# Deep-and-cross ranking model with embedding gather, MLP and sigmoid output

A Trainium2 kernel in raw Bass, and a series of changes to it. Each change is traced through the code, then its result is given.

The kernel scores 2048 rows in 16 tiles of 128: it gathers 26 embeddings per row into `x_raw`, transposes them on the tensor engine and runs three dense layers, with the three cross-layer vectors and the first 1664 entries of `out_w` appended as four extra columns of `w1`. Each fp32 operand of these layers is split into a float32r high part (scalar engine) and a low part (vector engine), and three matmul passes accumulate their products in PSUM. Weights arrive through the `stage` ring on the sync queue during the first tile and then stay resident, while the slots of `stage` that hold `h1`, `h2` and `h3` are reused for activations. The feature blocks of a tile are handled in `NG` groups that alternate between two `x_bank` banks, and layers 2 and 3 of a tile run inside the steps of later tiles or, where none are left, after the last step. Explicit counting semaphores order every engine and DMA; the cross layers and the sigmoid are finished once at the end from `dots`, `consts` and `h3_dots`.

## The reference

~~~python
import numpy as np
import jax
import jax.numpy as jnp
def _softmax(x, axis=-1):
    return jax.nn.softmax(x, axis=axis)
def _gelu(x):
    return jax.nn.gelu(x, approximate=True)
def _silu(x):
    return jax.nn.silu(x)
def _sigmoid(x):
    return jax.nn.sigmoid(x)
def _layernorm(x, axis=-1, eps=1e-05):
    m = jnp.mean(x, axis=axis, keepdims=True)
    v = jnp.var(x, axis=axis, keepdims=True)
    return (x - m) / jnp.sqrt(v + eps)
def _scatter_add(tgt, idx, src, axis=0):
    return tgt.at[idx].add(src)
def _segment_sum(src, seg, n):
    return jax.ops.segment_sum(src, seg, n)
kernel_name = 'mk_rec_standalone_d1_rec_r8_72999e'
def setup_inputs(seed: int=0):
    np.random.seed(seed)
    _w = jnp.asarray
    def _rec_inputs():
        import jax
        import jax.numpy as jnp
        _rk = jax.random.key(seed)
        r_ids = jnp.stack([jax.random.randint(jax.random.fold_in(jax.random.fold_in(_rk, 1), 0), (2048,), 449, 999945, jnp.int32), jax.random.randint(jax.random.fold_in(jax.random.fold_in(_rk, 1), 1), (2048,), 18, 999839, jnp.int32), jax.random.randint(jax.random.fold_in(jax.random.fold_in(_rk, 1), 2), (2048,), 611, 999903, jnp.int32), jax.random.randint(jax.random.fold_in(jax.random.fold_in(_rk, 1), 3), (2048,), 200, 999716, jnp.int32), jax.random.randint(jax.random.fold_in(jax.random.fold_in(_rk, 1), 4), (2048,), 1, 999701, jnp.int32), jax.random.randint(jax.random.fold_in(jax.random.fold_in(_rk, 1), 5), (2048,), 64, 999919, jnp.int32), jax.random.randint(jax.random.fold_in(jax.random.fold_in(_rk, 1), 6), (2048,), 28, 999409, jnp.int32), jax.random.randint(jax.random.fold_in(jax.random.fold_in(_rk, 1), 7), (2048,), 49, 999881, jnp.int32), jax.random.randint(jax.random.fold_in(jax.random.fold_in(_rk, 1), 8), (2048,), 81, 999921, jnp.int32), jax.random.randint(jax.random.fold_in(jax.random.fold_in(_rk, 1), 9), (2048,), 341, 999959, jnp.int32), jax.random.randint(jax.random.fold_in(jax.random.fold_in(_rk, 1), 10), (2048,), 145, 999885, jnp.int32), jax.random.randint(jax.random.fold_in(jax.random.fold_in(_rk, 1), 11), (2048,), 1564, 999830, jnp.int32), jax.random.randint(jax.random.fold_in(jax.random.fold_in(_rk, 1), 12), (2048,), 427, 999549, jnp.int32), jax.random.randint(jax.random.fold_in(jax.random.fold_in(_rk, 1), 13), (2048,), 331, 999050, jnp.int32), jax.random.randint(jax.random.fold_in(jax.random.fold_in(_rk, 1), 14), (2048,), 3, 999906, jnp.int32), jax.random.randint(jax.random.fold_in(jax.random.fold_in(_rk, 1), 15), (2048,), 62, 999689, jnp.int32), jax.random.randint(jax.random.fold_in(jax.random.fold_in(_rk, 1), 16), (2048,), 30, 999653, jnp.int32), jax.random.randint(jax.random.fold_in(jax.random.fold_in(_rk, 1), 17), (2048,), 574, 999883, jnp.int32), jax.random.randint(jax.random.fold_in(jax.random.fold_in(_rk, 1), 18), (2048,), 275, 999449, jnp.int32), jax.random.randint(jax.random.fold_in(jax.random.fold_in(_rk, 1), 19), (2048,), 6, 999437, jnp.int32), jax.random.randint(jax.random.fold_in(jax.random.fold_in(_rk, 1), 20), (2048,), 171, 999767, jnp.int32), jax.random.randint(jax.random.fold_in(jax.random.fold_in(_rk, 1), 21), (2048,), 782, 999991, jnp.int32), jax.random.randint(jax.random.fold_in(jax.random.fold_in(_rk, 1), 22), (2048,), 11, 999726, jnp.int32), jax.random.randint(jax.random.fold_in(jax.random.fold_in(_rk, 1), 23), (2048,), 276, 999500, jnp.int32), jax.random.randint(jax.random.fold_in(jax.random.fold_in(_rk, 1), 24), (2048,), 29, 999909, jnp.int32), jax.random.randint(jax.random.fold_in(jax.random.fold_in(_rk, 1), 25), (2048,), 42, 124982, jnp.int32)], axis=1)
        return r_ids
    r_ids = _rec_inputs()
    def _L0_rec_setup():
        import jax, jax.numpy as jnp
        import numpy as np
        B, F, E, H = (512, 26, 64, 125000)
        D = F * E
        key = jax.random.key(seed)
        ks = jax.random.split(key, 12)
        s = 0.02
        return {'ids': jax.random.randint(ks[0], (B, F), 0, H), 'emb': jax.random.normal(ks[1], (H, E), jnp.float32) * s, 'cross_w': jax.random.normal(ks[2], (3, D), jnp.float32) * s, 'cross_b': jnp.zeros((3, D), jnp.float32), 'w1': jax.random.normal(ks[3], (D, 1024), jnp.float32) * s, 'b1': jnp.zeros((1024,), jnp.float32), 'w2': jax.random.normal(ks[4], (1024, 512), jnp.float32) * s, 'b2': jnp.zeros((512,), jnp.float32), 'w3': jax.random.normal(ks[5], (512, 256), jnp.float32) * s, 'b3': jnp.zeros((256,), jnp.float32), 'out_w': jax.random.normal(ks[6], (D + 256, 1), jnp.float32) * s, 'out_b': jnp.zeros((), jnp.float32)}
    _L0_rec_all = _L0_rec_setup()
    _L0_rec_in = {k: v for k, v in _L0_rec_all.items() if k in ('emb', 'cross_w', 'cross_b', 'w1', 'b1', 'w2', 'b2', 'w3', 'b3', 'out_w', 'out_b')}
    del _L0_rec_all
    return {'r_ids': r_ids, 'L0_rec_emb': _L0_rec_in['emb'], 'L0_rec_cross_w': _L0_rec_in['cross_w'], 'L0_rec_cross_b': _L0_rec_in['cross_b'], 'L0_rec_w1': _L0_rec_in['w1'], 'L0_rec_b1': _L0_rec_in['b1'], 'L0_rec_w2': _L0_rec_in['w2'], 'L0_rec_b2': _L0_rec_in['b2'], 'L0_rec_w3': _L0_rec_in['w3'], 'L0_rec_b3': _L0_rec_in['b3'], 'L0_rec_out_w': _L0_rec_in['out_w'], 'L0_rec_out_b': _L0_rec_in['out_b']}
def reference(r_ids, L0_rec_emb, L0_rec_cross_w, L0_rec_cross_b, L0_rec_w1, L0_rec_b1, L0_rec_w2, L0_rec_b2, L0_rec_w3, L0_rec_b3, L0_rec_out_w, L0_rec_out_b):
    import jax
    import jax.numpy as jnp
    def _L0_rec_ref(ids, emb, cross_w, cross_b, w1, b1, w2, b2, w3, b3, out_w, out_b):
        import jax, jax.numpy as jnp
        import numpy as np
        B, F, E, H = (512, 26, 64, 125000)
        D = F * E
        x0 = emb[ids].reshape(ids.shape[0], -1)
        x = x0
        for i in range(cross_w.shape[0]):
            s = x @ cross_w[i]
            x = x0 * s[:, None] + cross_b[i] + x
        h = jax.nn.relu(x0 @ w1 + b1)
        h = jax.nn.relu(h @ w2 + b2)
        h = jax.nn.relu(h @ w3 + b3)
        logit = jnp.concatenate([x, h], axis=1) @ out_w + out_b
        return jax.nn.sigmoid(logit)
    y = _L0_rec_ref(r_ids, L0_rec_emb, L0_rec_cross_w, L0_rec_cross_b, L0_rec_w1, L0_rec_b1, L0_rec_w2, L0_rec_b2, L0_rec_w3, L0_rec_b3, L0_rec_out_w, L0_rec_out_b)
    return y
_drawn_inputs = setup_inputs
def setup_inputs(seed=0):
    import zlib
    import numpy as np
    out = dict(_drawn_inputs(seed))
    spreads = {'L0_rec_cross_b': (0.0, 0.8),
     'L0_rec_b1': (0.0, 0.8),
     'L0_rec_b2': (0.0, 0.8),
     'L0_rec_b3': (0.0, 0.494)}
    factors = {'L0_rec_emb': 8.0,
     'L0_rec_cross_w': 8.0,
     'L0_rec_w1': 8.0,
     'L0_rec_w2': 8.0,
     'L0_rec_w3': 8.0}
    for name, (base, spread) in spreads.items():
        noise = np.random.default_rng([zlib.crc32(name.encode()), seed]).standard_normal(out[name].shape)
        drawn = base * np.exp(spread * noise) if base else spread * noise
        out[name] = jnp.asarray(drawn.astype(out[name].dtype))
    for name, factor in factors.items():
        out[name] = (out[name] * factor).astype(out[name].dtype)
    return out
~~~

## The kernel

This version passes the check below.

~~~python
import concourse.bass as bass
from concourse import mybir
from contextlib import ExitStack
def dcn_ranker_kernel(nc, r_ids, emb, cross_w, cross_b, w1, b1, w2, b2, w3, b3, out_w, out_b, out):
    F32 = mybir.dt.float32
    F32R = mybir.dt.float32r
    I32 = mybir.dt.int32
    ALU = mybir.AluOpType
    ACT = mybir.ActivationFunctionType
    P = 128
    B, F = r_ids.shape
    H, E = emb.shape
    D = F * E
    N1, N2, N3 = w1.shape[1], w2.shape[1], w3.shape[1]
    CROSS = cross_w.shape[0]
    TILES = B // P
    K1, K2, K3 = D // P, N1 // P, N2 // P
    VECS = CROSS + 1
    W1C = N1 + VECS
    FPK = P // E
    GK = 4
    GROUPS = [list(range(k, min(k + GK, K1))) for k in range(0, K1, GK)]
    NG = len(GROUPS)
    NF = [len(g) * FPK for g in GROUPS]
    F0 = [g[0] * FPK for g in GROUPS]
    cut = -(-W1C // 3)
    cut += cut % 2
    PIECES = [(0, cut), (cut, W1C - (W1C - cut) // 2), (W1C - (W1C - cut) // 2, W1C)]
    assert all((b - a) % 2 == 0 and 256 <= b - a <= 512 for a, b in PIECES)
    HB = N1 // P // 2
    assert N1 % P == 0 and N2 == 4 * P and N3 <= 512 and NG % 2 == 0 and HB * P <= 512
    STAGE = N1
    W2K, W3K = STAGE // N2, STAGE // N3
    LOADS = [("w1", k, 1) for k in range(K1)]
    LOADS += [("w2", k, W2K) for k in range(0, K2, W2K)]
    LOADS += [("w3", k, W3K) for k in range(0, K3, W3K)]
    SLOTS = 4
    W1_SPLIT, W2_SPLIT, W3_SPLIT = K1, K1 + K2 // W2K, len(LOADS)
    ctx = ExitStack()
    with ctx:
        def sb(name, shape, dt=F32):
            return ctx.enter_context(nc.sbuf_tensor(name, shape, dt))
        def pb(name):
            return ctx.enter_context(nc.psum_tensor(name, [P, 512], F32))
        def sem(name):
            return ctx.enter_context(nc.semaphore(name))
        w1_hi, w1_lo = sb("w1_hi", [P, K1, W1C], F32R), sb("w1_lo", [P, K1, W1C], F32R)
        w2_hi, w2_lo = sb("w2_hi", [P, K2, N2], F32R), sb("w2_lo", [P, K2, N2], F32R)
        w3_hi, w3_lo = sb("w3_hi", [P, K3, N3], F32R), sb("w3_lo", [P, K3, N3], F32R)
        stage = sb("stage", [P, SLOTS, STAGE])
        h1, h2, h3 = stage[:, 2, :], stage[:, 3, 0:N2], stage[:, 3, N2:N2 + N3]
        b1_rows, b2_rows, b3_rows = sb("b1_rows", [P, N1]), sb("b2_rows", [P, N2]), sb("b3_rows", [P, N3])
        out_w_rows = sb("out_w_rows", [P, N3])
        out_b_rows = sb("out_b_rows", [P, 1])
        x_raw = sb("x_raw", [P, D])
        xT_hi, xT_lo = sb("xT_hi", [P, K1, P], F32R), sb("xT_lo", [P, K1, P], F32R)
        h1T_hi, h1T_lo = sb("h1T_hi", [P, K2, P], F32R), sb("h1T_lo", [P, K2, P], F32R)
        h2T_hi, h2T_lo = sb("h2T_hi", [P, K3, P], F32R), sb("h2T_lo", [P, K3, P], F32R)
        ids = sb("ids", [P, TILES * F], I32)
        idx = sb("idx", [P, TILES * F], I32)
        tile_idx = sb("tile_idx", [P, F], I32)
        assert D - 2 * TILES * F >= NF[0] * E
        clamped, wrap = x_raw[:, D - TILES * F:D], x_raw[:, D - 2 * TILES * F:D - TILES * F]
        VR = (2 * CROSS + 1) * K1
        vec_rows = sb("vec_rows", [VR, P])
        vec_cols = sb("vec_cols", [P, VR])
        identity = sb("identity", [P, P])
        ones = sb("ones", [P, P])
        bias_sums = sb("bias_sums", [P, CROSS, K1])
        products = sb("products", [P, K1])
        partials = sb("partials", [P, CROSS])
        consts = sb("consts", [P, CROSS])
        dots = sb("dots", [P, TILES, VECS])
        h3_dots = sb("h3_dots", [P, TILES])
        scale = sb("scale", [P, TILES])
        term = sb("term", [P, TILES])
        logits = sb("logits", [P, TILES])
        result = sb("result", [P, TILES])
        table = sb("table", [P, 1])
        l1_bank = [pb(f"l1_bank{i}") for i in range(3)]
        l23_bank = pb("l23_bank")
        x_bank = [pb(f"x_bank{i}") for i in range(2)]
        h_bank = [pb(f"h_bank{i}") for i in range(2)]
        ids_loaded = sem("ids_loaded")
        vecs_loaded = sem("vecs_loaded")
        rows_loaded = sem("rows_loaded")
        stage_loaded = [sem(f"stage_loaded{i}") for i in range(SLOTS)]
        hi_split = sem("hi_split")
        weights_split = sem("weights_split")
        identity_set = sem("identity_set")
        ones_set = sem("ones_set")
        vecs_transposed = sem("vecs_transposed")
        vec_cols_ready = sem("vec_cols_ready")
        cross_hi_ready = sem("cross_hi_ready")
        cross_ready = sem("cross_ready")
        partials_ready = sem("partials_ready")
        consts_summed = sem("consts_summed")
        gathered = [sem(f"gathered{g}") for g in range(NG)]
        gather_begun = sem("gather_begun")
        idx_ready = sem("idx_ready")
        x_transposed = sem("x_transposed")
        xT_hi_ready = sem("xT_hi_ready")
        xT_ready = sem("xT_ready")
        l1_done = sem("l1_done")
        h1_ready = sem("h1_ready")
        h1_transposed = sem("h1_transposed")
        h1T_hi_ready = sem("h1T_hi_ready")
        h1T_ready = sem("h1T_ready")
        l2_done = sem("l2_done")
        h2_ready = sem("h2_ready")
        h2_transposed = sem("h2_transposed")
        h2T_hi_ready = sem("h2T_hi_ready")
        h2T_ready = sem("h2T_ready")
        l3_done = sem("l3_done")
        h3_ready = sem("h3_ready")
        h3_read = sem("h3_read")
        chained = sem("chained")
        logits_ready = sem("logits_ready")
        result_ready = sem("result_ready")
        stored = sem("stored")
        block = ctx.enter_context(nc.Block())
        @block.sync
        def _(sync):
            sync.dma_start(ids[:, :], r_ids.rearrange("(p t) f -> p (t f)", p=P)).then_inc(ids_loaded, 16)
            for n, (name, k, m) in enumerate(LOADS):
                if n >= SLOTS:
                    sync.wait_ge(weights_split, n - SLOTS + 1)
                src = {"w1": w1, "w2": w2, "w3": w3}[name][k * P:(k + m) * P, :]
                dst = stage[:, n % SLOTS, :]
                if m > 1:
                    src = src.rearrange("(m p) c -> p m c", m=m)
                    dst = dst.rearrange("p (m c) -> p m c", m=m)
                sync.dma_start(dst, src).then_inc(stage_loaded[n % SLOTS], 16)
            sync.wait_ge(result_ready, 1)
            sync.dma_start(out[:, 0].rearrange("(p t) -> p t", p=P), result[:, :]).then_inc(stored, 16)
            sync.wait_ge(stored, 16)
        @block.gpsimd
        def _(pool):
            pool.memset(identity[:, :], 0.0).then_inc(identity_set, 1)
            pool.wait_ge(identity_set, 1)
            pool.affine_select(out=identity[:, :], in_=identity[:, :], compare_op=ALU.not_equal, fill=1.0,
                               base=0, pattern=[[-1, P]], channel_multiplier=1).then_inc(identity_set, 1)
            pool.memset(ones[:, :], 1.0).then_inc(ones_set, 1)
            with pool.Fori(0, TILES) as t:
                for g in range(NG):
                    pool.wait_ge(idx_ready, NG * t + g + 1)
                    pool.sem_inc(gather_begun, 1)
                    for f in range(F0[g], F0[g] + NF[g]):
                        pool.indirect_dma_start(
                            out=x_raw[:, f * E:(f + 1) * E], out_offset=None, in_=emb,
                            in_offset=bass.IndirectOffsetOnAxis(ap=tile_idx[:, f:f + 1], axis=0),
                        ).then_inc(gathered[g], 16)
        @block.scalar
        def _(act):
            act.dma_start(vec_rows[0:CROSS * K1, :], cross_w.rearrange("v (k p) -> (v k) p", p=P)).then_inc(vecs_loaded, 16)
            act.dma_start(vec_rows[CROSS * K1:VECS * K1, :],
                          out_w[0:D, 0].rearrange("(k p) -> k p", p=P)).then_inc(vecs_loaded, 16)
            act.dma_start(vec_rows[VECS * K1:VR, :], cross_b.rearrange("v (k p) -> (v k) p", p=P)).then_inc(vecs_loaded, 16)
            for rows, src in ((b1_rows, b1), (b2_rows, b2), (b3_rows, b3), (out_b_rows, out_b)):
                act.dma_start(rows[:, :], src.rearrange("(o n) -> o n", o=1).broadcast_to([P, src.shape[0]])).then_inc(rows_loaded, 16)
            act.dma_start(out_w_rows[:, :],
                          out_w[D:D + N3, 0].rearrange("(o n) -> o n", o=1).broadcast_to([P, N3])).then_inc(rows_loaded, 16)
            act.wait_ge(ones_set, 1)
            act.activation(table[:, :], ones[:, 0:1], ACT.Sigmoid)
            def split_hi(n):
                name, k, m = LOADS[n]
                act.wait_ge(stage_loaded[n % SLOTS], 16 * (n // SLOTS + 1))
                dst = {"w1": w1_hi, "w2": w2_hi, "w3": w3_hi}[name][:, k:k + m, 0:STAGE // m]
                src = stage[:, n % SLOTS, :].rearrange("p (m c) -> p m c", m=m)
                act.activation(dst, src, ACT.Copy).then_inc(hi_split, 1)
            def x_hi(t, g):
                act.wait_ge(x_transposed, NG * t + g + 1)
                ks, n = GROUPS[g], len(GROUPS[g])
                act.activation(xT_hi[:, ks[0]:ks[0] + n, :].rearrange("p k b -> p (k b)"),
                               x_bank[g % 2][:, 0:n * P], ACT.Copy).then_inc(xT_hi_ready, 1)
            def h1_hi(t):
                for half in range(2):
                    act.wait_ge(h1_transposed, 2 * t + half + 1)
                    act.activation(h1T_hi[:, half * HB:(half + 1) * HB, :].rearrange("p k b -> p (k b)"),
                                   h_bank[half][:, 0:HB * P], ACT.Relu).then_inc(h1T_hi_ready, 1)
            def h2_hi(t):
                act.wait_ge(h2_transposed, t + 1)
                act.activation(h2T_hi[:, :, :].rearrange("p k b -> p (k b)"), h_bank[0][:, 0:K3 * P],
                               ACT.Relu).then_inc(h2T_hi_ready, 1)
            def step(t, first=False, second=False, last=False):
                for g in range(NG):
                    if first:
                        for k in GROUPS[g]:
                            split_hi(k)
                        if g == 0:
                            x_hi(0, 0)
                    if g < NG - 1:
                        x_hi(t, g + 1)
                    elif first:
                        for n in range(W1_SPLIT, len(LOADS)):
                            split_hi(n)
                        x_hi(t + 1, 0)
                    elif not last:
                        x_hi(t + 1, 0)
                    if g == 0 and not first and not second:
                        h2_hi(t - 2)
                h1_hi(t)
            act.wait_ge(vecs_transposed, 1)
            act.activation(vec_cols[:, :], h_bank[0][:, 0:VR], ACT.Copy).then_inc(vec_cols_ready, 1)
            act.wait_ge(vec_cols_ready, 1)
            act.activation(w1_hi[:, :, N1:W1C], vec_cols[:, 0:VECS * K1].rearrange("p (v k) -> p k v", v=VECS),
                           ACT.Copy).then_inc(cross_hi_ready, 1)
            step(0, first=True)
            step(1, second=True)
            with act.Fori(2, TILES - 1) as t:
                step(t)
            step(TILES - 1, last=True)
            h2_hi(TILES - 2)
            h2_hi(TILES - 1)
            act.wait_ge(logits_ready, 1)
            act.activation(result[:, :], logits[:, :], ACT.Sigmoid).then_inc(result_ready, 1)
        @block.vector
        def _(dve):
            links = [0]
            def link(instruction):
                links[0] += 1
                instruction.then_inc(chained, 1)
                dve.wait_ge(chained, links[0])
            def split_lo(n):
                name, k, m = LOADS[n]
                dve.wait_ge(hi_split, n + 1)
                hi, lo = {"w1": (w1_hi, w1_lo), "w2": (w2_hi, w2_lo), "w3": (w3_hi, w3_lo)}[name]
                src = stage[:, n % SLOTS, :].rearrange("p (m c) -> p m c", m=m)
                dve.tensor_tensor(lo[:, k:k + m, 0:STAGE // m], src, hi[:, k:k + m, 0:STAGE // m].bitcast(F32),
                                  ALU.subtract).then_inc(weights_split, 1)
            def copy_idx(t, g):
                dve.tensor_copy(tile_idx[:, F0[g]:F0[g] + NF[g]], idx[:, bass.ds(t * F + F0[g], NF[g])]).then_inc(idx_ready, 1)
            def x_lo(t, g, next_tile=True):
                dve.wait_ge(xT_hi_ready, NG * t + g + 1)
                ks, n = GROUPS[g], len(GROUPS[g])
                dve.tensor_tensor(xT_lo[:, ks[0]:ks[0] + n, :].rearrange("p k b -> p (k b)"), x_bank[g % 2][:, 0:n * P],
                                  xT_hi[:, ks[0]:ks[0] + n, :].rearrange("p k b -> p (k b)").bitcast(F32),
                                  ALU.subtract).then_inc(xT_ready, 1)
                if next_tile:
                    copy_idx(t + 1, g)
            def relu_lo(bank, cols, hi, lo, done):
                dve.scalar_tensor_tensor(out=lo, in0=bank[:, 0:cols], scalar=0.0, in1=hi.bitcast(F32),
                                         op0=ALU.max, op1=ALU.subtract).then_inc(done, 1)
            def l1_out(t, first=False):
                if first:
                    dve.wait_ge(weights_split, len(LOADS))
                dve.wait_ge(l1_done, t + 1)
                for (a, b), bank in zip(PIECES, l1_bank):
                    e = min(b, N1)
                    last = dve.tensor_tensor(h1[:, a:e], bank[:, 0:e - a], b1_rows[:, a:e], ALU.add)
                a = PIECES[-1][0]
                dve.tensor_copy(dots[:, bass.ds(t, 1), :].rearrange("p t v -> p (t v)"),
                                l1_bank[-1][:, N1 - a:W1C - a]).then_inc(h1_ready, 1)
            def l2_out(t):
                dve.wait_ge(l2_done, t + 1)
                dve.tensor_tensor(h2[:, :], l23_bank[:, 0:N2], b2_rows[:, :], ALU.add).then_inc(h2_ready, 1)
            def l3_out(t):
                dve.wait_ge(l3_done, t + 1)
                dve.tensor_tensor(h3[:, :], l23_bank[:, 0:N3], b3_rows[:, :], ALU.add).then_inc(h3_ready, 1)
                dve.wait_ge(h3_ready, t + 1)
                dve.scalar_tensor_tensor(out=h3[:, :], in0=h3[:, :], scalar=0.0, in1=out_w_rows[:, :], op0=ALU.max,
                                         op1=ALU.mult, accum_out=h3_dots[:, bass.ds(t, 1)]).then_inc(h3_read, 1)
            def h1_lo(t):
                for half in range(2):
                    dve.wait_ge(h1T_hi_ready, 2 * t + half + 1)
                    part = slice(half * HB, (half + 1) * HB)
                    relu_lo(h_bank[half], HB * P, h1T_hi[:, part, :].rearrange("p k b -> p (k b)"),
                            h1T_lo[:, part, :].rearrange("p k b -> p (k b)"), h1T_ready)
            def h2_lo(t):
                dve.wait_ge(h2T_hi_ready, t + 1)
                relu_lo(h_bank[0], K3 * P, h2T_hi[:, :, :].rearrange("p k b -> p (k b)"),
                        h2T_lo[:, :, :].rearrange("p k b -> p (k b)"), h2T_ready)
            def cross_consts():
                b = vec_cols[:, VECS * K1:VR].rearrange("p (v k) -> p v k", v=CROSS)
                link(dve.tensor_copy(bias_sums[:, 0, :], b[:, 0, :]))
                for i in range(1, CROSS):
                    link(dve.tensor_tensor(bias_sums[:, i, :], bias_sums[:, i - 1, :], b[:, i, :], ALU.add))
                for i in range(CROSS):
                    link(dve.tensor_tensor_reduce(out=products[:, :], in0=bias_sums[:, i, :],
                                                  in1=vec_cols[:, (i + 1) * K1:(i + 2) * K1], scale=1.0, scalar=0.0,
                                                  op0=ALU.mult, op1=ALU.add, accum_out=partials[:, i:i + 1]))
                dve.tensor_copy(products[:, 0:1], partials[:, 0:1]).then_inc(partials_ready, 1)
                dve.wait_ge(consts_summed, 1)
                link(dve.tensor_copy(consts[:, :], h_bank[1][:, 0:CROSS]))
            def step(t, first=False, second=False, before_last=False, last=False):
                for g in range(NG):
                    if first:
                        for k in GROUPS[g]:
                            split_lo(k)
                        if g == 0:
                            x_lo(0, 0)
                    if g < NG - 1:
                        x_lo(t, g + 1, next_tile=not last)
                    elif first:
                        for n in range(W1_SPLIT, len(LOADS)):
                            split_lo(n)
                        x_lo(t + 1, 0)
                    elif not last:
                        x_lo(t + 1, 0, next_tile=not before_last)
                    if g == 0 and not first and not second:
                        h2_lo(t - 2)
                    if g == 1 and not first and not second:
                        l3_out(t - 2)
                l1_out(t, first)
                if not first:
                    l2_out(t - 1)
                h1_lo(t)
            def to_indices(a, b):
                c, w = clamped[:, a:b], wrap[:, a:b]
                link(dve.tensor_scalar(c, ids[:, a:b], float(-H), float(H - 1), ALU.max, ALU.min))
                link(dve.tensor_scalar(w, c, 0.0, float(H), ALU.is_lt, ALU.mult))
                link(dve.tensor_tensor(idx[:, a:b], c, w, ALU.add))
            dve.wait_ge(ids_loaded, 16)
            to_indices(0, F)
            copy_idx(0, 0)
            to_indices(F, TILES * F)
            for g in range(1, NG):
                copy_idx(0, g)
            dve.wait_ge(cross_hi_ready, 1)
            dve.tensor_tensor(w1_lo[:, :, N1:W1C], vec_cols[:, 0:VECS * K1].rearrange("p (v k) -> p k v", v=VECS),
                              w1_hi[:, :, N1:W1C].bitcast(F32), ALU.subtract).then_inc(cross_ready, 1)
            cross_consts()
            dve.wait_ge(rows_loaded, 5 * 16)
            step(0, first=True)
            step(1, second=True)
            T = TILES - 1
            with dve.Fori(2, T - 1) as t:
                step(t)
            step(T - 1, before_last=True)
            step(T, last=True)
            h2_lo(T - 1)
            l3_out(T - 1)
            l2_out(T)
            h2_lo(T)
            l3_out(T)
            link(dve.tensor_scalar(scale[:, :], dots[:, :, 0], 1.0, None, ALU.add))
            for i in range(1, CROSS):
                link(dve.tensor_tensor(term[:, :], scale[:, :], dots[:, :, i], ALU.mult))
                link(dve.scalar_tensor_tensor(out=scale[:, :], in0=term[:, :], scalar=consts[:, i - 1:i], in1=scale[:, :],
                                              op0=ALU.add, op1=ALU.add))
            link(dve.tensor_tensor(term[:, :], scale[:, :], dots[:, :, CROSS], ALU.mult))
            dve.wait_ge(h3_read, TILES)
            link(dve.scalar_tensor_tensor(out=term[:, :], in0=term[:, :], scalar=consts[:, CROSS - 1:CROSS],
                                          in1=h3_dots[:, :], op0=ALU.add, op1=ALU.add))
            dve.tensor_scalar(logits[:, :], term[:, :], out_b_rows[:, 0:1], None, ALU.add).then_inc(logits_ready, 1)
        @block.tensor
        def _(pe):
            def three_passes(bank_of, hi, lo, w_hi, w_lo, k, last_k):
                for n, (x, w) in enumerate(((hi, w_hi), (hi, w_lo), (lo, w_hi))):
                    for bank, a, b in bank_of:
                        done = pe.matmul(bank[:, 0:b - a], x[:, k, :], w[:, k, a:b],
                                         start=(k == 0 and n == 0), stop=(k == last_k and n == 2))
                return done
            def transpose_x(t, g):
                if not (isinstance(t, int) and NG * t + g < 2):
                    pe.wait_ge(xT_ready, NG * t + g - 1)
                pe.wait_ge(gathered[g], 16 * NF[g] * (t + 1))
                for i, k in enumerate(GROUPS[g]):
                    done = pe.transpose(x_bank[g % 2][:, i * P:(i + 1) * P], x_raw[:, k * P:(k + 1) * P], identity[:, :])
                done.then_inc(x_transposed, 1)
            def l1(t, g, first=False):
                if g == 0 and not first:
                    pe.wait_ge(h1_ready, t)
                pe.wait_ge(xT_ready, NG * t + g + 1)
                for k in GROUPS[g]:
                    if first:
                        pe.wait_ge(weights_split, k + 1)
                    done = three_passes([(l1_bank[i], a, b) for i, (a, b) in enumerate(PIECES)],
                                        xT_hi, xT_lo, w1_hi, w1_lo, k, K1 - 1)
                if g == NG - 1:
                    done.then_inc(l1_done, 1)
            def transpose_h1(t):
                pe.wait_ge(h1_ready, t + 1)
                for half in range(2):
                    for i in range(HB):
                        k = half * HB + i
                        done = pe.transpose(h_bank[half][:, i * P:(i + 1) * P], h1[:, k * P:(k + 1) * P], identity[:, :])
                    done.then_inc(h1_transposed, 1)
            def l2(t, first=False, reread=True):
                if first:
                    pe.wait_ge(weights_split, W2_SPLIT)
                if reread:
                    pe.wait_ge(h3_ready, t)
                pe.wait_ge(h1T_ready, 2 * t + 2)
                for k in range(K2):
                    done = three_passes([(l23_bank, 0, N2)], h1T_hi, h1T_lo, w2_hi, w2_lo, k, K2 - 1)
                done.then_inc(l2_done, 1)
            def transpose_h2(t):
                pe.wait_ge(h2_ready, t + 1)
                pe.wait_ge(h1T_ready, 2 * t + 3)
                transpose_h2_now()
            def transpose_h2_now():
                for i in range(K3):
                    done = pe.transpose(h_bank[0][:, i * P:(i + 1) * P], h2[:, i * P:(i + 1) * P], identity[:, :])
                done.then_inc(h2_transposed, 1)
            def l3(t):
                pe.wait_ge(h2T_ready, t + 1)
                for k in range(K3):
                    done = three_passes([(l23_bank, 0, N3)], h2T_hi, h2T_lo, w3_hi, w3_lo, k, K3 - 1)
                done.then_inc(l3_done, 1)
            def step(t, first=False, second=False, last=False):
                for g in range(NG):
                    if first:
                        l1(t, g, first)
                    if g < NG - 1:
                        transpose_x(t, g + 1)
                    elif not last:
                        transpose_x(t + 1, 0)
                    if not first:
                        l1(t, g)
                    if g == 0 and not first and not second:
                        transpose_h2(t - 2)
                    if g == 1 and not first and not second:
                        l3(t - 2)
                if not first:
                    l2(t - 1, first=second, reread=not second)
                transpose_h1(t)
            pe.wait_ge(identity_set, 2)
            pe.wait_ge(vecs_loaded, 3 * 16)
            pe.transpose(h_bank[0][:, 0:VR], vec_rows[:, :], identity[0:VR, 0:VR]).then_inc(vecs_transposed, 1)
            pe.wait_ge(ones_set, 1)
            pe.wait_ge(partials_ready, 1)
            pe.matmul(h_bank[1][:, 0:CROSS], ones[:, :], partials[:, :], start=True, stop=True).then_inc(consts_summed, 1)
            pe.wait_ge(cross_ready, 1)
            transpose_x(0, 0)
            step(0, first=True)
            step(1, second=True)
            with pe.Fori(2, TILES - 1) as t:
                step(t)
            T = TILES - 1
            step(T, last=True)
            transpose_h2(T - 1)
            l3(T - 1)
            l2(T)
            pe.wait_ge(h2_ready, T + 1)
            transpose_h2_now()
            l3(T)
_INS = ["r_ids", "L0_rec_emb", "L0_rec_cross_w", "L0_rec_cross_b", "L0_rec_w1", "L0_rec_b1", "L0_rec_w2", "L0_rec_b2",
        "L0_rec_w3", "L0_rec_b3", "L0_rec_out_w", "L0_rec_out_b"]
def kernel(**inputs):
    import numpy as _np
    import concourse.bacc as _bacc
    from concourse import mybir as _mybir
    from concourse.bass_utils import run_bass_kernel_spmd as _run
    nc = _bacc.Bacc("TRN2", target_bir_lowering=False, num_devices=1)
    arrays, args = {}, []
    for name in _INS:
        a = _np.ascontiguousarray(inputs[name])
        if a.ndim == 0:
            a = a.reshape(1)
        arrays[f"in_{name}"] = a
        args.append(nc.dram_tensor(f"in_{name}", a.shape, _mybir.dt.from_np(a.dtype), kind="ExternalInput").ap())
    rows = inputs["r_ids"].shape[0]
    args.append(nc.dram_tensor("out_0", (rows, 1), _mybir.dt.float32, kind="ExternalOutput").ap())
    dcn_ranker_kernel(nc, *args)
    r = _run(nc, [arrays], core_ids=[0])
    return r.results[0]["out_0"]
~~~

## The check

Each version is built for the chip and then run in the instruction-level simulator with its race detector on. The run must end, and the outputs must be finite and agree with the reference within bounds. A version can fail by a data race (a PSUM bank conflict among them), a semaphore race, a deadlock, NaN or inf, wrong values, a read of memory that it has not written, or a refusal by the build. The simulator fills memory that was never written with NaN and refuses most reads of bytes that still belong to an earlier tile.

## Change 1, to the kernel above

~~~diff
--- before.py
+++ after.py
@@ -34,7 +34,7 @@
     LOADS = [("w1", k, 1) for k in range(K1)]
     LOADS += [("w2", k, W2K) for k in range(0, K2, W2K)]
     LOADS += [("w3", k, W3K) for k in range(0, K3, W3K)]
-    SLOTS = 4
+    SLOTS = 2
     W1_SPLIT, W2_SPLIT, W3_SPLIT = K1, K1 + K2 // W2K, len(LOADS)
     ctx = ExitStack()
     with ctx:
@@ -48,19 +48,20 @@
         w2_hi, w2_lo = sb("w2_hi", [P, K2, N2], F32R), sb("w2_lo", [P, K2, N2], F32R)
         w3_hi, w3_lo = sb("w3_hi", [P, K3, N3], F32R), sb("w3_lo", [P, K3, N3], F32R)
         stage = sb("stage", [P, SLOTS, STAGE])
-        h1, h2, h3 = stage[:, 2, :], stage[:, 3, 0:N2], stage[:, 3, N2:N2 + N3]
         b1_rows, b2_rows, b3_rows = sb("b1_rows", [P, N1]), sb("b2_rows", [P, N2]), sb("b3_rows", [P, N3])
         out_w_rows = sb("out_w_rows", [P, N3])
         out_b_rows = sb("out_b_rows", [P, 1])
         x_raw = sb("x_raw", [P, D])
         xT_hi, xT_lo = sb("xT_hi", [P, K1, P], F32R), sb("xT_lo", [P, K1, P], F32R)
+        h1 = sb("h1", [P, N1])
         h1T_hi, h1T_lo = sb("h1T_hi", [P, K2, P], F32R), sb("h1T_lo", [P, K2, P], F32R)
+        h2 = sb("h2", [P, N2])
         h2T_hi, h2T_lo = sb("h2T_hi", [P, K3, P], F32R), sb("h2T_lo", [P, K3, P], F32R)
+        h3 = sb("h3", [P, N3])
         ids = sb("ids", [P, TILES * F], I32)
         idx = sb("idx", [P, TILES * F], I32)
         tile_idx = sb("tile_idx", [P, F], I32)
-        assert D - 2 * TILES * F >= NF[0] * E
-        clamped, wrap = x_raw[:, D - TILES * F:D], x_raw[:, D - 2 * TILES * F:D - TILES * F]
+        clamped, wrap = h1[:, 0:TILES * F], h1[:, 512:512 + TILES * F]
         VR = (2 * CROSS + 1) * K1
         vec_rows = sb("vec_rows", [VR, P])
         vec_cols = sb("vec_cols", [P, VR])
@@ -241,9 +242,7 @@
             def relu_lo(bank, cols, hi, lo, done):
                 dve.scalar_tensor_tensor(out=lo, in0=bank[:, 0:cols], scalar=0.0, in1=hi.bitcast(F32),
                                          op0=ALU.max, op1=ALU.subtract).then_inc(done, 1)
-            def l1_out(t, first=False):
-                if first:
-                    dve.wait_ge(weights_split, len(LOADS))
+            def l1_out(t):
                 dve.wait_ge(l1_done, t + 1)
                 for (a, b), bank in zip(PIECES, l1_bank):
                     e = min(b, N1)
@@ -301,20 +300,15 @@
                         h2_lo(t - 2)
                     if g == 1 and not first and not second:
                         l3_out(t - 2)
-                l1_out(t, first)
+                l1_out(t)
                 if not first:
                     l2_out(t - 1)
                 h1_lo(t)
-            def to_indices(a, b):
-                c, w = clamped[:, a:b], wrap[:, a:b]
-                link(dve.tensor_scalar(c, ids[:, a:b], float(-H), float(H - 1), ALU.max, ALU.min))
-                link(dve.tensor_scalar(w, c, 0.0, float(H), ALU.is_lt, ALU.mult))
-                link(dve.tensor_tensor(idx[:, a:b], c, w, ALU.add))
             dve.wait_ge(ids_loaded, 16)
-            to_indices(0, F)
-            copy_idx(0, 0)
-            to_indices(F, TILES * F)
-            for g in range(1, NG):
+            link(dve.tensor_scalar(clamped, ids[:, :], float(-H), float(H - 1), ALU.max, ALU.min))
+            link(dve.tensor_scalar(wrap, clamped, 0.0, float(H), ALU.is_lt, ALU.mult))
+            link(dve.tensor_tensor(idx[:, :], clamped, wrap, ALU.add))
+            for g in range(NG):
                 copy_idx(0, g)
             dve.wait_ge(cross_hi_ready, 1)
             dve.tensor_tensor(w1_lo[:, :, N1:W1C], vec_cols[:, 0:VECS * K1].rearrange("p (v k) -> p k v", v=VECS),
~~~

The change cuts `SLOTS` to 2, gives `h1`, `h2` and `h3` their own buffers, moves `clamped` and `wrap` into `h1`, computes the indices in one pass, and drops the wait in `l1_out`. Two things are to be checked: whether both splits have read a `stage` slot before its next load, and whether `clamped` and `wrap` are dead before `l1_out` writes `h1`.

Load `n` goes into `stage[:, n % SLOTS, :]` behind `sync.wait_ge(weights_split, n - SLOTS + 1)`, which for loads 2 to 17 asks for n − 1. `split_lo` runs for 0 to 17 in order with one increment each, so n − 1 increments include `split_lo(n - 2)`, the slot's previous reader. That call had waited for `hi_split` of n − 1, which needs `split_hi(n - 2)`. Both reads are therefore over before the load, and each slot has one load in flight.

`clamped` is columns 0:416 of `h1` and `wrap` is 512:928, disjoint and inside 1024. Their last reader is the add into `idx[:, :]`; its `link` makes the vector engine wait for `chained` of 3. `l1_out(0)` comes after that wait on the same engine, so both are dead. Its pieces write 0:344, 344:686 and 686:1024, so `transpose_h1` meets no leftover index.

`h1` is no longer part of `stage`, so the dropped `weights_split` wait protected no byte of it. `stage` loses 8192 bytes per partition and the three new buffers take 7168, so the memory suffices.

Verdict: it passes the check.

Result: the version passed the check.

## Change 2, on top of change 1

~~~diff
--- before.py
+++ after.py
@@ -61,7 +61,8 @@
         ids = sb("ids", [P, TILES * F], I32)
         idx = sb("idx", [P, TILES * F], I32)
         tile_idx = sb("tile_idx", [P, F], I32)
-        clamped, wrap = h1[:, 0:TILES * F], h1[:, 512:512 + TILES * F]
+        assert D - 2 * TILES * F >= NF[0] * E
+        clamped, wrap = x_raw[:, D - TILES * F:D], x_raw[:, D - 2 * TILES * F:D - TILES * F]
         VR = (2 * CROSS + 1) * K1
         vec_rows = sb("vec_rows", [VR, P])
         vec_cols = sb("vec_cols", [P, VR])
~~~

The change moves `clamped` and `wrap` from `h1` to the last columns of `x_raw` and restores the assert on their room, keeping the one-pass index computation. Two things are to be checked: whether the last read of `clamped` and `wrap` precedes any gather into their columns, and whether the gathers have overwritten those columns before `transpose_x` reads them.

`wrap` is columns 832:1248 of `x_raw` and `clamped` is 1248:1664; the assert compares 832 with `NF[0] * E` = 512 and holds. The last instruction that reads either is the add into `idx[:, :]`, the third `link`, after which the vector engine waits for `chained` of 3. All four `copy_idx(0, g)` calls stand behind that wait. The gather loop issues group `g` of tile 0 only after `idx_ready` of `g + 1`, so no gather of any group starts while `clamped` or `wrap` is still to be read.

The 26 gathers of a tile write 64 columns each, 0:1664 together, so every leftover column is replaced: groups 1, 2 and 3 cover 512:1024, 1024:1536 and 1536:1664. Before `transpose_x(0, g)` reads its group, `pe.wait_ge(gathered[g], 16 * NF[g] * (t + 1))` asks for 128, 128, 128 and 32.

Those numbers are the full increments of all gathers of the group, 8, 8, 8 and 2 times 16, so no wait can pass with one gather unfinished. The transposes read embeddings only.

Verdict: it passes the check.

Result: the version passed the check.

## Change 3, to the kernel above

~~~diff
--- before.py
+++ after.py
@@ -59,8 +59,7 @@
         ids = sb("ids", [P, TILES * F], I32)
         idx = sb("idx", [P, TILES * F], I32)
         tile_idx = sb("tile_idx", [P, F], I32)
-        assert D - 2 * TILES * F >= NF[0] * E
-        clamped, wrap = x_raw[:, D - TILES * F:D], x_raw[:, D - 2 * TILES * F:D - TILES * F]
+        clamped, wrap = h1[:, 0:TILES * F], h1[:, 512:512 + TILES * F]
         VR = (2 * CROSS + 1) * K1
         vec_rows = sb("vec_rows", [VR, P])
         vec_cols = sb("vec_cols", [P, VR])
~~~

The change moves `clamped` and `wrap` from the tail of `x_raw` to two column ranges of `h1`, which is `stage[:, 2, :]`, and drops the assert. Two things are to be checked: whether the two ranges fit in `h1` without overlapping, and whether the weight loads into that slot of `stage` are ordered against every access to `clamped` and `wrap`.

`h1` is `stage[:, 2, :]`, 1024 columns wide. `TILES * F` is 416, so `clamped` takes columns 0:416 and `wrap` takes 512:928. Both ranges fit, and they do not overlap.

Slot 2 is also the destination of weight load 2. The wait on `weights_split` stands under `if n >= SLOTS:`, so with `SLOTS = 4` loads 0 to 3 are issued right behind the `ids` load with no wait at all. Load 2 writes all 1024 columns of the slot with rows 256 to 383 of `w1` and signals `stage_loaded[2]`.

On the vector engine, `to_indices(0, F)` writes `clamped[:, 0:26]` after `dve.wait_ge(ids_loaded, 16)` alone; nothing ahead of it waits on `stage_loaded[2]`. `ids_loaded` counts only the `ids` load, and the Trainium skill's page "DMA: Bandwidth & Descriptors" states that completion is not FIFO per issuing engine. The two writes to the same columns are unordered. The load can replace a clamped index before `idx` is computed, or an index can replace a weight before `split_hi(2)` reads it.

Verdict: it fails with a data race.

Result: the version failed with a data race.

~~~text
RaceCondition: Single-core race (core 0)
WRITE(stage) without proper synchronization with prior op WRITE(stage) that updates stage_loaded2 to 16, but this WRITE only waited on stage_loaded2 >= 0. The prior op is SDMA packets on HWDGE queue of SP (qSPDynamicHW) engines 0,1,2,3,4,5,6,7,8,9,10,11,12,13,14,15 (#3 on engine 0).
Prior Instruction I-55 :  SP DMACopy out=[dt.float32@stage_set+2048:[[4096, 128], [1, 1024]]] in=[dt.float32@in_L0_rec_w1_set+262144:[[1024, 128], [1, 1024]]] queue=qSPDynamicHW mode=Copy oob_is_err=True cce_op=AluOpType.bypass single_packet=False ant_dge_precooked=True  update:S[stage_loaded2]+=16
[cut]
~~~
